# A change to a kernel

A Trainium2 kernel in Tile for eight cores. Each change is traced through the code before it is run; then its result is given, and at the end why.

## The inputs

From the reference program:

~~~python
kernel_name = 'mk_cond_seq_d2_seqx_r2_caf0f7'
~~~

The reference program's inputs, by name, type and shape, before any split over the cores:

~~~text
x: bfloat16 [16, 512, 512]
cond_2048: bfloat16 [16, 1024]
mask_BxS_ff1: bfloat16 [16, 512]
mask_BxSx1_fk1: bfloat16 [16, 512, 1]
L0_cond_norm_w: bfloat16 [512]
L0_cond_norm_b: bfloat16 [512]
L0_cond_q_w: bfloat16 [512, 512]
L0_cond_q_b: bfloat16 [512]
L0_cond_k_w: bfloat16 [512, 512]
L0_cond_k_b: bfloat16 [512]
L0_cond_v_w: bfloat16 [512, 512]
L0_cond_v_b: bfloat16 [512]
L0_cond_emb_w: bfloat16 [1024, 1024]
L0_cond_emb_b: bfloat16 [1024]
L0_cond_sb_norm_w: bfloat16 [512]
L0_cond_sb_norm_b: bfloat16 [512]
L0_cond_out_w: bfloat16 [512, 512]
L0_cond_out_b: bfloat16 [512]
L1_cond_ln_w: bfloat16 [512]
L1_cond_ln_b: bfloat16 [512]
L1_cond_Wq: bfloat16 [512, 512]
L1_cond_bq: bfloat16 [512]
L1_cond_Wk: bfloat16 [512, 512]
L1_cond_bk: bfloat16 [512]
L1_cond_Wv: bfloat16 [512, 512]
L1_cond_bv: bfloat16 [512]
L1_cond_W_emb: bfloat16 [1024, 1024]
L1_cond_b_emb: bfloat16 [1024]
L1_cond_ln2_w: bfloat16 [512]
L1_cond_ln2_b: bfloat16 [512]
L1_cond_W_out: bfloat16 [512, 512]
L1_cond_b_out: bfloat16 [512]
~~~

## The kernel

This version passes the check below.

~~~python
import numpy as np
import concourse.bass as bass
import concourse.tile as tile
from concourse import mybir
from concourse.libnrt import ArmIdentity, get_dma_mask_from_physical
F32 = mybir.dt.float32
BF = mybir.dt.bfloat16
ALU = mybir.AluOpType
ACTF = mybir.ActivationFunctionType
ENG = mybir.EngineType
AX = mybir.AxisListType
P = 128
T = 512
D = 512
NT = 4
KT = 4
H0, L0D = 16, 32
EPS = 1e-5
NB = 2
CORES = 8
def input_shard_spec():
    a = ("core_a", "core_b", "hbm")
    return {
        "x": (a, None, None),
        "cond_2048": (a, None),
        "mask_BxS_ff1": (a, None),
        "mask_BxSx1_fk1": (a, None, None),
    }
def _phys_of_rank(arm, rank):
    want = arm.logical - arm.logical % 8 + rank
    base = int(arm) - int(arm) % 8
    for k in range(base, base + 8):
        other = ArmIdentity(k, n=128)
        if other.logical == want:
            return other.pa
    raise AssertionError("rank not on this chip")
class Kern:
    def __init__(self, tc, ins, outs):
        self.tc, self.nc, self.ins, self.out = tc, tc.nc, ins, outs[0]
    def load(self):
        nc, ins = self.nc, self.ins
        c = self.const
        self.xs = [c.tile([P, NT, D], BF, name=f"x{b}") for b in range(NB)]
        src = [ins["x"][b].rearrange("(t p) d -> p t d", p=P) for b in range(NB)]
        self.W = {}
        for n in ("L0_cond_q_w", "L0_cond_k_w", "L0_cond_v_w", "L0_cond_out_w",
                  "L1_cond_Wq", "L1_cond_Wk", "L1_cond_Wv", "L1_cond_W_out"):
            self.W[n] = c.tile([P, KT, D], BF, name="w_" + n)
        for n in ("L0_cond_emb_w", "L1_cond_W_emb"):
            self.W[n] = c.tile([P, 8, 2 * D], BF, tag="emb", name="w_" + n)
        def ld(eng, n):
            eng.dma_start(out=self.W[n][:], in_=ins[n].rearrange("(k p) o -> p k o", p=P))
        self.rows = [c.tile([32, P], BF, name="rows0"), c.tile([P, P], BF, name="rows1")]
        self.col = {}
        self.nrows = [0, 0]
        def row(eng, i, key, ap, n):
            at = self.nrows[i]
            eng.dma_start(out=self.rows[i][at : at + n, :], in_=ap)
            self.col[key] = (i, at, n)
            self.nrows[i] += n
        def vec(n):
            return ins[n].rearrange("(k p) -> k p", p=P)
        for t in (0, 2):
            nc.sync.dma_start(out=self.xs[0][:, t : t + 2, :], in_=src[0][:, t : t + 2, :])
        for n in ("L0_cond_norm_w", "L0_cond_norm_b", "L0_cond_q_b", "L0_cond_k_b"):
            row(nc.scalar, 0, n, vec(n), 4)
        ld(nc.sync, "L0_cond_q_w")
        row(nc.gpsimd, 0, "mask0", ins["mask_BxS_ff1"].rearrange("b (t p) -> (b t) p", p=P), 8)
        ld(nc.sync, "L0_cond_k_w")
        ld(nc.sync, "L0_cond_v_w")
        self.brow = {}
        def br(eng, n):
            self.brow[n] = c.tile([P, D], BF, name="br_" + n)
            eng.dma_start(out=self.brow[n][:], in_=ins[n].rearrange("(o d) -> o d", o=1).broadcast_to([P, D]))
        br(nc.scalar, "L0_cond_v_b")
        nc.sync.dma_start(out=self.xs[1][:], in_=src[1])
        def rows_late():
            row(nc.sync, 1, "cond", ins["cond_2048"].rearrange("b (k p) -> (b k) p", p=P), 16)
            for n, k in (("L0_cond_sb_norm_w", 4), ("L0_cond_sb_norm_b", 4), ("L0_cond_emb_b", 8),
                         ("L1_cond_ln_w", 4), ("L1_cond_ln_b", 4), ("L1_cond_bq", 4),
                         ("L1_cond_ln2_w", 4), ("L1_cond_ln2_b", 4), ("L1_cond_b_emb", 8)):
                row(nc.sync, 1, n, vec(n), k)
            row(nc.sync, 1, "mask1", ins["mask_BxSx1_fk1"].rearrange("b (t p) o -> (b t) (p o)", p=P), 8)
        def weights_late():
            ld(nc.sync, "L0_cond_emb_w")
            br(nc.sync, "L0_cond_out_b")
            for n in ("L0_cond_out_w", "L1_cond_Wk", "L1_cond_Wv", "L1_cond_Wq"):
                ld(nc.sync, n)
            br(nc.sync, "L1_cond_bv")
            br(nc.sync, "L1_cond_b_out")
            ld(nc.sync, "L1_cond_W_out")
            ld(nc.sync, "L1_cond_W_emb")
        self.rows_late, self.weights_late = rows_late, weights_late
    def consts(self):
        nc, c = self.nc, self.const
        self.ident = c.tile([P, P], BF, name="ident")
        nc.gpsimd.memset(self.ident[:], 0.0)
        nc.gpsimd.affine_select(out=self.ident[:], in_=self.ident[:], compare_op=ALU.not_equal, fill=1.0,
                                base=0, pattern=[[-1, P]], channel_multiplier=1)
        self.ones = c.tile([1, P], BF, name="ones")
        nc.gpsimd.memset(self.ones[:], 1.0)
        self.onec = c.tile([P, 1], BF, name="onec")
        nc.gpsimd.memset(self.onec[:], 1.0)
        self.mhalf = c.tile([P, 8], F32, name="mhalf")
        nc.gpsimd.memset(self.mhalf[:], -0.5)
        self.att_bd = []
        for i in range(NB):
            t = c.tile([P, 4, P], BF, name=f"attbd{i}")
            nc.gpsimd.memset(t[:], 0.0)
            self.att_bd.append(t)
        self.hones = c.tile([P, 2], BF, name="hones")
        nc.gpsimd.memset(self.hones[:], 0.0)
        nc.gpsimd.memset(self.hones[0:64, 0:1], 1.0)
        nc.gpsimd.memset(self.hones[64:128, 1:2], 1.0)
        self.cols = [c.tile([P, P], F32, name=f"cols{i}") for i in range(2)]
    def make_cols(self, i):
        nc, n = self.nc, self.nrows[i]
        pt = self.ps.tile([P, P], BF, tag="g", name=f"pt_rows{i}")
        nc.tensor.transpose(pt[:, :n], self.rows[i][:n, :], self.ident[:n, :n])
        nc.vector.tensor_copy(self.cols[i][:, :n], pt[:, :n])
    def C(self, key, i=None, n=1):
        w, at, cnt = self.col[key]
        if i is None:
            return self.cols[w][:, at : at + cnt]
        return self.cols[w][:, at + i : at + i + n]
    def mask_prep(self, m):
        nc, c = self.nc, self.const
        t = c.tile([P, 8], F32, name="t_" + m)
        nc.vector.tensor_scalar(t[:], self.C(m), -1.0, 1e6, ALU.add, ALU.mult)
        e, w = self.ew[m], self.mw[m]
        nc.scalar.activation(e[:], t[:], ACTF.Exp)
        nc.vector.tensor_tensor(w[:], e[:], self.C(m), ALU.mult)
    def cond_prep(self):
        nc, c = self.nc, self.const
        u = c.tile([P, 16], F32, name="u_c")
        nc.vector.tensor_scalar(u[:], self.C("cond"), 0.5, None, ALU.mult)
        th = c.tile([P, 16], F32, name="th_c")
        nc.scalar.activation(th[:], u[:], ACTF.Tanh)
        nc.vector.scalar_tensor_tensor(self.scT[:], th[:], 1.0, u[:], ALU.add, ALU.mult)
    LAT = 0.17
    INF = 1e9
    def op(self, eng, dur, ready, fn):
        at = ready + self.LAT
        if eng == "T":
            at = max(at, self.tpe)
            self.tpe = at + dur
        else:
            iv = self.busy[eng]
            for a, e in iv:
                if e <= at:
                    continue
                if a - at >= dur:
                    break
                at = max(at, e)
            iv.append((at, at + dur))
            iv.sort()
        self.ops.append((at, len(self.ops), fn))
        return at + dur
    def probe(self, eng, dur, ready):
        at = ready + self.LAT
        for a, e in self.busy[eng]:
            if e <= at:
                continue
            if a - at >= dur:
                break
            at = max(at, e)
        return at + dur
    def take(self, tag):
        pool = self.gslots() if tag == "g" else self.slots[tag]
        i = min(range(len(pool)), key=lambda k: pool[k])
        at = pool[i]
        assert at < self.INF, tag
        pool[i] = self.INF
        return pool, i, at
    def gslots(self):
        if self.att_left == 0 and min(self.slots["sc"]) < min(self.slots["g"]):
            return self.slots["sc"]
        return self.slots["g"]
    def gtile(self, sl, shape, dt, name):
        if sl[0] is self.slots["sc"]:
            return self.tile(self.pss, shape, dt, "sc", name)
        return self.tile(self.ps, shape, dt, "g", name)
    @staticmethod
    def free(slot, at):
        slot[0][slot[1]] = at
    def need(self, *tags):
        for tag in tags:
            while min(self.slots[tag]) >= self.INF:
                yield "t", tag
    def spawn(self, prio, gen):
        self.threads.append([prio, len(self.threads), gen, 0.0, "g", None])
    def advance(self):
        while self.threads:
            best = None
            for th in self.threads:
                prio, n, gen, ready, slot, key = th
                if key is not None and key[0] == "t":
                    ready = min(self.slots[key[1]])
                    if ready >= self.INF:
                        continue
                elif key is not None:
                    if key[1] not in self.done:
                        continue
                    ready = max(ready, self.done[key[1]])
                if slot == "sc":
                    ready = max(ready, sorted(self.slots["sc"])[1])
                elif slot == "g":
                    ready = max(ready, min(self.gslots()))
                k = (0, prio, n) if ready + self.LAT <= self.tpe + 0.02 else (1, ready, prio)
                if best is None or k < best[0]:
                    best = (k, th)
            th = best[1]
            try:
                r = next(th[2])
            except StopIteration:
                self.threads.remove(th)
                continue
            th[3], th[4], th[5] = 0.0, "-", None
            if isinstance(r, tuple) and r[0] in ("w", "t"):
                th[5] = r
            elif isinstance(r, tuple):
                th[3], th[4] = r
            else:
                th[3], th[4] = r, "g"
    def emit(self, lo, hi):
        for at, n, fn in sorted((o for o in self.ops if lo <= o[0] < hi), key=lambda o: o[:2]):
            fn()
    class Lazy:
        def __init__(self, make):
            self.make, self.t = make, None
        def __getitem__(self, k):
            if self.t is None:
                self.t = self.make()
            return self.t[k]
    def tile(self, pool, shape, dt, tag, name, **kw):
        return self.Lazy(lambda: pool.tile(shape, dt, tag=tag, name=name, **kw))
    def wtile(self, shape, dt, tag, name):
        return self.tile(self.work, shape, dt, tag, name, bufs=len(self.slots[tag]))
    def emb(self, L, ready):
        nc, c = self.nc, self.const
        wn, bn, gn, sn = (("L0_cond_emb_w", "L0_cond_emb_b", "L0_cond_sb_norm_w", "L0_cond_sb_norm_b"),
                          ("L1_cond_W_emb", "L1_cond_b_emb", "L1_cond_ln2_w", "L1_cond_ln2_b"))[L]
        yield ready
        sl = self.take("g")
        pe = self.gtile(sl, [P, 8, 2], F32, f"pe{L}")
        rhs = self.scT[:].rearrange("p (b k) -> p k b", b=2)
        def mm(j):
            for k in range(8):
                nc.tensor.matmul(pe[:, j, :], self.W[wn][:, k, j * P : (j + 1) * P], rhs[:, k, :],
                                 start=(k == 0), stop=(k == 7))
        r = max(ready, sl[2])
        for j in range(8):
            r = self.op("T", 0.22, r if j == 0 else 0, lambda j=j: mm(j))
            if j % 2 == 1:
                yield 0.0, "-"
        e = c.tile([P, 8, 2], F32, name=f"e{L}")
        half = c.tile([P, 4, 2], F32, name=f"half{L}")
        G = c.tile([P, 4, 2], F32, name=f"G{L}")
        S = c.tile([P, 4, 2], F32, name=f"S{L}")
        def col(key, n):
            return self.C(key).rearrange("p (j o) -> p j o", o=1).broadcast_to([P, n, 2])
        v = nc.vector
        r = self.op("D", 0.1, r, lambda: v.tensor_tensor(e[:], pe[:], col(bn, 8), ALU.add))
        self.free(sl, r)
        r = self.op("D", 0.08, r, lambda: v.tensor_scalar(half[:], e[:, 0:4, :], 1.0, 0.5, ALU.add, ALU.mult))
        self.op("D", 0.08, r, lambda: v.tensor_tensor(G[:], half[:], col(gn, 4), ALU.mult))
        r = self.op("D", 0.08, r, lambda: v.tensor_tensor(S[:], half[:], col(sn, 4), ALU.mult))
        r = self.op("D", 0.08, r, lambda: v.scalar_tensor_tensor(S[:], e[:, 4:8, :], 0.5, S[:], ALU.mult, ALU.add))
        self.GS[L] = (G, S)
        self.done["emb", L] = r
    def ln(self, src, ts, name, ready):
        nc = self.nc
        n = len(ts)
        yield from self.need("z")
        sl = self.take("z")
        mv = self.tile(self.small, [P, 2, 2], F32, "mv", f"mv_{name}")
        rs = self.tile(self.small, [P, 2], F32, "rs", f"rs_{name}")
        z = self.wtile([P, 2, D], BF, "z", f"z_{name}")
        r = 0
        for i, t in enumerate(ts):
            st = self.tile(self.small, [P, 6], F32, "st", f"st_{name}{t}")
            r1 = self.op("D", 0.6, ready[i], lambda st=st, t=t: nc.vector.bn_stats(st[:], src[:, t, :]))
            r1 = self.op("D", 0.08, r1, lambda st=st, i=i: nc.vector.bn_aggr(mv[:, i, :], st[:]))
            r = max(r, r1)
        def rstd():
            nc.gpsimd.tensor_scalar(rs[:, :n], mv[:, :n, 1], EPS, None, ALU.add)
            nc.gpsimd.tensor_tensor(rs[:, :n], rs[:, :n], self.mhalf[:, 0:n], ALU.pow)
        r = self.op("P", 1.0, r, rstd)
        rz = []
        for i, t in enumerate(ts):
            at = max(r, sl[2])
            e = "P" if self.probe("P", 1.54, at) < self.probe("D", 0.33, at) else "D"
            eng = nc.gpsimd if e == "P" else nc.vector
            rz.append(self.op(e, 1.54 if e == "P" else 0.33, at, lambda i=i, t=t, eng=eng: eng.tensor_scalar(
                z[:, i, :], src[:, t, :], mv[:, i, 0:1], rs[:, i : i + 1], ALU.subtract, ALU.mult)))
        self.rz = (z, sl, max(rz))
    def affine(self, eng, out, in_, w, b):
        nc = self.nc
        if eng == "A":
            nc.scalar.activation(out, in_, ACTF.Identity, scale=w, bias=b)
        else:
            nc.vector.tensor_scalar(out, in_, w, b, ALU.mult, ALU.add)
    def xpose(self, z, zs, n, name, r):
        nc = self.nc
        sl = self.take("g")
        pt = self.gtile(sl, [P, KT, n * P], BF, f"pt_{name}")
        def tr(k):
            for i in range(n):
                nc.tensor.transpose(pt[:, k, i * P : (i + 1) * P], z[:, i, k * P : (k + 1) * P], self.ident[:])
        r = max(r, sl[2])
        ends = []
        for k in range(KT):
            ends.append(self.op("T", 0.07 * n, r if k == 0 else 0, lambda k=k: tr(k)))
        self.free(zs, ends[-1])
        return pt, ends[-1], sl
    def to_xT(self, src, ts, wn, bn, xT, name, ready):
        yield from self.ln(src, ts, name, ready)
        rz = self.rz
        yield rz[2]
        self.to_xT2(rz, ts, wn, bn, xT, name)
    def to_xT2(self, rz, ts, wn, bn, xT, name):
        n, t0 = len(ts), ts[0] * P
        z, zs, r = rz
        pt, end, sl = self.xpose(z, zs, n, name, r)
        r = 0
        da, dd = 0.27 + 0.09 * n, 0.06 + 0.13 * n
        for k in range(KT):
            e = "A" if self.probe("A", da, end) < self.probe("D", dd, end) else "D"
            r = max(r, self.op(e, da if e == "A" else dd, end, lambda k=k, e=e: self.affine(
                e, xT[:, k, t0 : t0 + n * P], pt[:, k, :], self.C(wn, k), self.C(bn, k))))
        self.free(sl, r)
        self.rx = r
    def proj(self, lhs, rhs, n, name, ready, more=None):
        nc = self.nc
        sl = self.take("g")
        pt = self.gtile(sl, [P, 512], F32, name)
        def mm():
            for k in range(KT):
                nc.tensor.matmul(pt[:, :n], lhs(k), rhs(k), start=(k == 0), stop=(k == KT - 1 and more is None))
        idle = max(ready, sl[2]) - max(self.tpe, sl[2] + self.LAT) - 0.3
        if n == 512 and idle > 0.5:
            w = self.W["L0_cond_q_w"]
            def keep():
                for i in range(min(8, int(idle / 0.27))):
                    nc.tensor.matmul(pt[:, :n], self.ident[:], w[:, 0, :n], start=True, stop=True)
            self.op("T", idle, sl[2], keep)
        end = self.op("T", 0.06 + 1.03 * n / 512, max(ready, sl[2]), mm)
        if more is not None:
            end = self.op("T", 0.27, more[1], lambda: more[0](pt))
        return pt, end, sl
    def front0(self, b):
        nc = self.nc
        yield from self.need("xT")
        xs_, qs, ks, vs = (self.take(t) for t in ("xT", "QT", "KT", "V"))
        xT = self.wtile([P, KT, T], BF, "xT", f"xT0_{b}")
        QT = self.wtile([P, 4, T], BF, "QT", f"QT{b}")
        KTt = self.wtile([P, 4, T], BF, "KT", f"KT{b}")
        V = self.wtile([P, NT, H0, 33], BF, "V", f"V0_{b}")
        self.q0[b] = (QT, KTt, V, qs, ks, vs)
        rx = 0
        zs = []
        for ts in ([0, 1], [2, 3]):
            yield from self.ln(self.xs[b], ts, f"a{b}{ts[0]}", [2.5 + 0.4 * (t // 2) for t in ts] if b == 0 else [10.5, 10.5])
            zs.append(self.rz)
        if b == 0:
            sl = self.take("g")
            self.free(sl, self.op("D", 0.4, 5.5, self.prep0))
        for ts, rz in zip(([0, 1], [2, 3]), zs):
            yield rz[2]
            self.to_xT2(rz, ts, "L0_cond_norm_w", "L0_cond_norm_b", xT, f"a{b}{ts[0]}")
            rx = max(rx, self.rx)
        def ew(t):
            nc.gpsimd.tensor_copy(V[:, t, :, 32:33], self.ew["mask0"][:, b * 4 + t : b * 4 + t + 1].rearrange("p (a o) -> p a o", a=1).broadcast_to([P, H0, 1]))
        def qk(g):
            for i, (dst, wn, bn) in enumerate(((QT, "L0_cond_q_w", "L0_cond_q_b"), (KTt, "L0_cond_k_w", "L0_cond_k_b"))):
                yield max(rx, 7.8 + 1.7 * i)
                pq, end, sl = self.proj(lambda k, wn=wn: self.W[wn][:, k, g * P : (g + 1) * P], lambda k: xT[:, k, :], T, f"pq{b}{g}", max(rx, 7.8 + 1.7 * i))
                e = "A" if self.probe("A", 0.57, end) < self.probe("D", 0.66, end) else "D"
                def evac(e=e, dst=dst, pq=pq, bn=bn):
                    if e == "A":
                        nc.scalar.activation(dst[:, g, :], pq[:], ACTF.Identity, bias=self.C(bn, g))
                    else:
                        nc.vector.tensor_scalar(dst[:, g, :], pq[:], self.C(bn, g), None, ALU.add)
                r = self.op(e, 0.57 if e == "A" else 0.66, end, evac)
                self.free(sl, r)
                self.done["qk", b, g] = max(r, self.done.get(("q", b, g), 0))
                if i == 0:
                    self.done["q", b, g] = r
                    del self.done["qk", b, g]
        def v(t):
            yield from self.need("bm")
            s = self.mw["mask0"][:, b * 4 + t : b * 4 + t + 1]
            bs = self.take("bm")
            bm = self.wtile([P, D], BF, "bm", f"bm0_{b}{t}")
            rb = self.op("P", 0.14, 7.5, lambda: ew(t))
            rb = self.op("P", 1.54, max(bs[2], 9.7), lambda: nc.gpsimd.tensor_scalar(bm[:], self.brow["L0_cond_v_b"][:], s, None, ALU.mult))
            rw = max(rx, 11.2)
            yield rw
            pv, end, sl = self.proj(lambda k: xT[:, k, t * P : (t + 1) * P], lambda k: self.W["L0_cond_v_w"][:, k, :], T, f"pv{b}{t}", rw)
            r = self.op("D", 0.66, max(end, rb), lambda: nc.vector.scalar_tensor_tensor(
                V[:, t, :, 0:32], pv[:].rearrange("p (h l) -> p h l", h=H0), s,
                bm[:].rearrange("p (h l) -> p h l", h=H0), ALU.mult, ALU.add))
            self.free(sl, r)
            self.free(bs, r)
            self.done["v", b, t] = r
            self.rv = end
        yield from qk(0)
        for t in range(NT):
            yield from v(t)
            if t == 1:
                yield from qk(1)
        for g in range(2, 4):
            yield from qk(g)
        self.free(xs_, self.tpe)
    def att0(self, b):
        nc = self.nc
        yield "w", ("qk", b, 0)
        QT, KTt, V, qs, ks, vs = self.q0[b]
        yield from self.need("y")
        ysl = self.take("y")
        y = self.wtile([P, NT, D], BF, "y", f"y0_{b}")
        self.y0[b] = (y, ysl)
        pend = []
        def av(half, g, prs, r):
            sl = self.take("g")
            py = self.gtile(sl, [P, 2, 4, 33], F32, f"py{b}{g}{half}")
            def mm():
                for j in range(2):
                    for rr in range(4):
                        for mt in range(NT):
                            nc.tensor.matmul(py[:, j, rr, :], prs[mt // 2][0][:, rr, mt % 2, j * P : (j + 1) * P], V[:, mt, 4 * g + rr, :],
                                             start=(mt == 0), stop=(mt == NT - 1))
            end = self.op("T", 0.9, max(r, sl[2]), mm)
            for pr, ps in prs:
                self.free(ps, end)
            rd = self.rcp[b][:, (half * 4 + g) * 8 : (half * 4 + g) * 8 + 8].rearrange("p (j r o) -> p j r o", j=2, o=1)
            e = self.op("D", 0.12, end, lambda: nc.vector.reciprocal(rd, py[:, :, :, 32:33]))
            e = self.op("D", 0.34, e, lambda: nc.vector.tensor_tensor(
                y[:, half * 2 : half * 2 + 2, g * P : (g + 1) * P].rearrange("p j (r l) -> p j r l", r=4),
                py[:, :, :, 0:32], rd.broadcast_to([P, 2, 4, 32]), ALU.mult))
            self.free(sl, e)
            if g == 3:
                self.done["y0", b, half] = e
            return end
        for half in range(2):
            q0 = half * 256
            for g in range(4):
                if half == 0:
                    yield "w", ("qk", b, g)
                rq = self.done["qk", b, g]
                prs, r = [], 0
                for mp in range(2):
                    yield from self.need("pr")
                    yield max(rq, min(self.slots["pr"])), "sc"
                    yield from self.need("pr")
                    psl = self.take("pr")
                    pr = self.tile(self.pp, [P, 4, 2, 256], BF, "probs", f"probs{b}{g}{half}{mp}")
                    prs.append((pr, psl))
                    s0, s1 = self.take("sc"), self.take("sc")
                    sc = [self.tile(self.pss, [P, 2, 2, 256], F32, "sc", f"sc{b}{g}{half}{mp}{i}") for i in range(2)]
                    def mm(mp=mp, sc=sc, g=g, q0=q0):
                        for j in range(2):
                            mt = 2 * mp + j
                            for rr in range(4):
                                rows = slice(32 * rr, 32 * rr + 32)
                                nc.tensor.matmul(sc[rr // 2][:, rr % 2, j, :], KTt[rows, g, mt * P : (mt + 1) * P], QT[rows, g, q0 : q0 + 256], start=True, stop=True)
                    end = self.op("T", 0.65, max(rq, s0[2], s1[2]), mm)
                    for i, sl in enumerate((s0, s1)):
                        r = self.op("A", 0.905, max(end, psl[2]), lambda i=i, pr=pr, sc=sc: nc.scalar.activation(
                            pr[:, 2 * i : 2 * i + 2, :, :], sc[i][:], ACTF.Exp))
                        self.free(sl, r)
                    if mp == 0 and pend:
                        if half == 0 and g == 1:
                            yield "w", ("v", b, 3)
                        p = pend.pop()
                        ra = max(p[3], self.done["v", b, 3])
                        yield ra
                        av(p[0], p[1], p[2], ra)
                pend.append((half, g, prs, r))
        p = pend.pop()
        yield p[3]
        end = av(*p)
        for sl in (qs, ks, vs):
            self.free(sl, end)
        self.att_left -= 1
    def post(self, L, b, y, ry, xb, dst, ts, name):
        nc = self.nc
        wn = ("L0_cond_out_w", "L1_cond_W_out")[L]
        n = len(ts)
        yield from self.ln(y, ts, f"p{name}", ry)
        z, zs, r = self.rz
        yield "w", ("emb", L)
        r = max(r, self.done["emb", L])
        G, S = self.GS[L]
        yield from self.need("hT", "th")
        yield r
        yield from self.need("hT", "th")
        hs, ths = self.take("hT"), self.take("th")
        pt, end, sl = self.xpose(z, zs, n, f"p{name}", r)
        hT = self.wtile([P, KT, 2 * P], BF, "hT", f"hT{name}")
        th = self.wtile([P, KT, 2 * P], BF, "th", f"th{name}")
        w = n * P
        rr = []
        for k in range(KT):
            da, dd = 0.27 + 0.09 * n, 0.06 + 0.13 * n
            e = "A" if self.probe("A", 2 * da, end) < self.probe("D", dd, end) else "D"
            rd = self.op(e, da if e == "A" else dd, max(end, hs[2]), lambda k=k, e=e: self.affine(
                e, hT[:, k, :w], pt[:, k, :], G[:, k, b : b + 1], S[:, k, b : b + 1]))
            ra = self.op("A", 0.27 + 0.09 * n, max(end, ths[2]), lambda k=k: nc.scalar.activation(
                th[:, k, :w], pt[:, k, :], ACTF.Tanh, scale=G[:, k, b : b + 1], bias=S[:, k, b : b + 1]))
            rr.append(max(ra, rd))
        self.free(sl, max(rr))
        r = 0
        for kk in (0, 2):
            r = max(r, self.op("D", 0.06 + 0.27 * n, max(rr[kk : kk + 2]), lambda kk=kk: nc.vector.scalar_tensor_tensor(
                th[:, kk : kk + 2, :w], th[:, kk : kk + 2, :w], 1.0, hT[:, kk : kk + 2, :w], ALU.add, ALU.mult)))
        self.free(hs, r)
        for i, t in enumerate(ts):
            yield r
            at = max(r, self.tpe) + 1.3
            byact = self.probe("A", 0.49, at + 0.25) < self.probe("D", 0.62, at)
            xr = self.xready[L, b]
            po, end, sl = self.proj(lambda k, i=i: th[:, k, i * P : (i + 1) * P], lambda k: self.W[wn][:, k, :], 512, f"po{name}{t}", r,
                                    (lambda po, t=t: nc.tensor.matmul(po[:], self.ident[:], xb[:, t, :], start=False, stop=True), xr) if byact else None)
            if byact:
                e = self.op("A", 0.49, end, lambda po=po, t=t: nc.scalar.copy(dst[:, t, :], po[:]))
            else:
                e = self.op("D", 0.62, max(end, xr), lambda po=po, t=t: nc.vector.tensor_tensor(dst[:, t, :], po[:], xb[:, t, :], ALU.add))
            self.free(sl, e)
            self.done["x", L, b, t] = e
        self.free(ths, end)
    def addbias(self, src, bn, ts, dst, r):
        e = r
        for t in ts:
            e = self.op("P", 1.11, r, lambda t=t: self.nc.gpsimd.tensor_tensor(dst[:, t, :], src[:, t, :], self.brow[bn][:], ALU.add))
        return e
    def mid(self, b, ts):
        nc = self.nc
        half = ts[-1] // 2
        yield "w", ("y0", b, half)
        if b not in self.x1:
            self.x1[b] = self.wtile([P, NT, D], BF, "x1", f"x1_{b}")
        x1 = self.x1[b]
        r = self.done["y0", b, half]
        self.xready[0, b] = max(self.xready.get((0, b), 0), self.addbias(self.xs[b], "L0_cond_out_b", ts, self.xs[b], 26.0))
        y, ysl = self.y0[b]
        yield from self.post(0, b, y, [r] * len(ts), self.xs[b], x1, ts, f"0{b}{ts[0]}")
        if ts[-1] == 3:
            self.free(ysl, self.tpe)
        if b not in self.st:
            yield from self.need("xT", "KT", "QT", "V")
            st = self.st[b] = {}
            for k, tag, shape in (("xT", "xT", [P, KT, T]), ("EK", "KT", [P, NT, D]), ("EQ", "QT", [P, 4, T]), ("V", "V", [P, NT, 4, 129])):
                st[k] = self.wtile(shape, BF, tag, f"{k}1_{b}")
                st["s", k] = self.take(tag)
        st = self.st[b]
        rs = max(st["s", k][2] for k in ("xT", "EK", "EQ", "V"))
        xT, EK, V, EQ = st["xT"], st["EK"], st["V"], st["EQ"]
        rx1 = [max(self.done["x", 0, b, t], rs) for t in ts]
        yield from self.to_xT(x1, ts, "L1_cond_ln_w", "L1_cond_ln_b", xT, f"l1{b}{ts[0]}", rx1)
        rx = self.rx
        self.xready[1, b] = max(self.xready.get((1, b), 0), self.addbias(x1, "L1_cond_b_out", ts, x1, rx))
        n, t0 = len(ts) * P, ts[0] * P
        for t in ts:
            s = self.mw["mask1"][:, b * 4 + t : b * 4 + t + 1]
            yield rx
            pk, end, sl = self.proj(lambda k, t=t: xT[:, k, t * P : (t + 1) * P], lambda k: self.W["L1_cond_Wk"][:, k, :], 512, f"pk1{b}{t}", rx)
            e1 = self.op("A", 0.48, end, lambda pk=pk, t=t: nc.scalar.activation(EK[:, t, :], pk[:], ACTF.Exp))
            self.free(sl, e1)
            yield rx
            self.op("P", 0.14, max(rs, rx - 3.0), lambda t=t: nc.gpsimd.tensor_copy(
                V[:, t, :, 128:129], self.ew["mask1"][:, b * 4 + t : b * 4 + t + 1].rearrange("p (a o) -> p a o", a=1).broadcast_to([P, 4, 1])))
            pv, end, sl = self.proj(lambda k, t=t: xT[:, k, t * P : (t + 1) * P], lambda k: self.W["L1_cond_Wv"][:, k, :], 512, f"pv1{b}{t}", rx,
                                    (lambda pv: nc.tensor.matmul(pv[:], self.ones[0:1, :], self.brow["L1_cond_bv"][0:1, :], start=False, stop=True), 0))
            byact = self.probe("A", 0.52, end) < self.probe("D", 0.66, end)
            def evac(pv=pv, t=t, s=s, byact=byact):
                src = pv[:].rearrange("p (h l) -> p h l", h=4)
                if byact:
                    nc.scalar.activation(V[:, t, :, 0:128], src, ACTF.Copy, scale=s)
                else:
                    nc.vector.tensor_scalar(V[:, t, :, 0:128], src, s, None, ALU.mult)
            e2 = self.op("A" if byact else "D", 0.52 if byact else 0.66, end, evac)
            self.free(sl, e2)
            self.done["kv1", b, t] = max(e1, e2)
        rf = 0
        for g in range(4):
            yield rx
            pq, end, sl = self.proj(lambda k, g=g: self.W["L1_cond_Wq"][:, k, g * P : (g + 1) * P], lambda k: xT[:, k, t0 : t0 + n], n, f"pq1{b}{g}", rx)
            e = self.op("A", 0.27 + 0.09 * len(ts), end, lambda pq=pq, g=g: nc.scalar.activation(
                EQ[:, g, t0 : t0 + n], pq[:, :n], ACTF.Exp, bias=self.C("L1_cond_bq", g)))
            self.free(sl, e)
            rf = max(rf, e)
        st["left"] = st.get("left", NT) - len(ts)
        if st["left"] == 0:
            self.free(st["s", "xT"], end)
        yield rf
        sl = self.take("g")
        pd = self.gtile(sl, [P, 8 * len(ts)], F32, f"pd{b}{ts[0]}")
        def dens():
            for i, t in enumerate(ts):
                for q in range(4):
                    nc.tensor.matmul(pd[:, 8 * i + 2 * q : 8 * i + 2 * q + 2], EQ[:, q, t * P : (t + 1) * P], self.hones[:], start=True, stop=True)
        end = self.op("T", 0.28 * len(ts), max(rf, sl[2]), dens)
        at = 64 + 8 * ts[0]
        rf = self.op("D", 0.1, end, lambda: nc.vector.reciprocal(self.rcp[b][:, at : at + 8 * len(ts)], pd[:]))
        self.free(sl, rf)
        for t in ts:
            self.done["f1", b, t] = rf
    def l1(self, b):
        nc = self.nc
        for t in range(NT):
            yield "w", ("kv1", b, t)
        st, bd = self.st[b], self.att_bd[b]
        r0 = max(self.done["kv1", b, t] for t in range(NT))
        e, rks = 0, []
        for q2 in range(2):
            yield r0
            sl = self.take("g")
            pa = self.gtile(sl, [P, 2, 129], F32, f"pa{b}{q2}")
            def mm(pa=pa, q2=q2):
                for j in range(2):
                    q = q2 * 2 + j
                    for t in range(NT):
                        nc.tensor.matmul(pa[:, j, :], st["EK"][:, t, q * P : (q + 1) * P], st["V"][:, t, q, :], start=(t == 0), stop=(t == NT - 1))
            end = self.op("T", 0.55, max(r0, sl[2]), mm)
            rk = self.rcp[b][:, 96 + 2 * q2 : 98 + 2 * q2].rearrange("p (j o) -> p j o", o=1)
            r1 = self.op("D", 0.1, end, lambda rk=rk, pa=pa: nc.vector.reciprocal(rk, pa[:, :, 128:129]))
            rks.append(r1)
            def bdw(hh, rk=rk, pa=pa, q2=q2):
                s = slice(64 * hh, 64 * hh + 64)
                nc.vector.tensor_tensor(bd[s, q2 * 2 : q2 * 2 + 2, 64 * hh : 64 * hh + 64], pa[s, :, 64 * hh : 64 * hh + 64],
                                        rk[s, :, :].broadcast_to([64, 2, 64]), ALU.mult)
            r2 = self.op("D", 0.21, r1, lambda f=bdw: f(0))
            r2 = max(r2, self.op("D", 0.21, r1, lambda f=bdw: f(1)))
            self.free(sl, r2)
            e = max(e, r2)
        for k in ("EK", "V"):
            self.free(st["s", k], end)
        self.done["bd", b] = e
        c = self.const
        rcp = self.rcp[b]
        cnt = [c.tile([P, 1], BF, name=f"cnt{b}{i}") for i in range(2)]
        flag = c.tile([1, 1], mybir.dt.int32, name=f"flag{b}")
        def count(i, w, r):
            ok = c.tile([P, w.stop - w.start], F32, name=f"ok{b}{i}")
            r = self.op("D", 0.15, r, lambda: nc.vector.tensor_scalar(ok[:], rcp[:, w], LO, None, ALU.is_ge))
            return self.op("D", 0.25, r, lambda: nc.vector.scalar_tensor_tensor(
                ok[:], rcp[:, w], HI, ok[:], ALU.is_le, ALU.mult, accum_out=cnt[i][:]))
        for t in range(NT):
            yield "w", ("f1", b, t)
        rq = max(self.done["f1", b, t] for t in range(NT))
        rc = max(count(1, slice(96, 100), max(rks)), count(0, slice(0, 96), rq))
        yield rc
        sl = self.take("g")
        pc = self.gtile(sl, [1, 1], F32, f"pc{b}")
        def total():
            for i in range(2):
                nc.tensor.matmul(pc[:], cnt[i][:], self.onec[:], start=(i == 0), stop=(i == 1))
        r = self.op("T", 0.1, max(rc, sl[2]), total)
        r = self.op("D", 0.1, r, lambda: nc.vector.tensor_scalar(flag[:], pc[:], NOK, None, ALU.is_lt))
        at = max(r, e, self.xready[1, b]) + 0.35
        for g in "DAP":
            self.busy[g].append((at, at + 0.5))
            self.busy[g].sort()
        self.tpe = max(self.tpe, at + 0.5)
        self.ops.append((r0, len(self.ops), lambda: self.tc.mark_branch_hint_location(
            f"guard{b}", "LikelyTaken", engines=[ENG.PE, ENG.DVE, ENG.Activation, ENG.Pool])))
        self.ops.append((at, len(self.ops), lambda: self.guard(b, flag)))
        self.free(sl, at + 0.5)
        self.done["ok", b] = at + 0.5
    def last(self, b, ts):
        nc = self.nc
        yield "w", ("ok", b)
        st, bd, x1, r0 = self.st[b], self.att_bd[b], self.x1[b], self.done["ok", b]
        if b not in self.y1:
            yield from self.need("y")
            if b not in self.y1:
                ysl = self.take("y")
                self.y1[b] = (self.wtile([P, NT, D], BF, "y", f"y1_{b}"), ysl)
        y, ysl = self.y1[b]
        ry = []
        for t in ts:
            r = 0
            for q2 in range(2):
                yield max(r0, ysl[2])
                sl = self.take("g")
                py = self.gtile(sl, [P, 2, P], F32, f"py1{b}{t}{q2}")
                def mm(py=py, t=t, q2=q2):
                    for j in range(2):
                        q = q2 * 2 + j
                        nc.tensor.matmul(py[:, j, :], st["EQ"][:, q, t * P : (t + 1) * P], bd[:, q, :], start=True, stop=True)
                end = self.op("T", 0.15, max(r0, sl[2], ysl[2]), mm)
                at = 64 + 8 * t + 4 * q2
                rq = self.rcp[b][:, at : at + 4].rearrange("p (q h o) -> p q h o", q=2, o=1)
                e = self.op("D", 0.34, end, lambda py=py, rq=rq, t=t, q2=q2: nc.vector.tensor_tensor(
                    y[:, t, q2 * 256 : q2 * 256 + 256].rearrange("p (q h l) -> p q h l", q=2, h=2),
                    py[:].rearrange("p q (h l) -> p q h l", h=2), rq.broadcast_to([P, 2, 2, 64]), ALU.mult))
                self.free(sl, e)
                r = max(r, e)
            ry.append(r)
        st["left2"] = st.get("left2", NT) - len(ts)
        if st["left2"] == 0:
            self.free(st["s", "EQ"], end)
        yield from self.post(1, b, y, ry, x1, x1, ts, f"1{b}{ts[0]}")
        st["left3"] = st.get("left3", NT) - len(ts)
        if st["left3"] == 0:
            self.free(ysl, self.tpe)
    def guard(self, b, flag):
        nc = self.nc
        bad = nc.values_load(flag[0:1, 0:1], min_val=0, max_val=1, skip_runtime_bounds_check_because="a comparison result")
        with self.tc.If(bad > 0, preferred_fallthrough_block=True, label=f"guard{b}"):
            with self.tc.tile_pool(name=f"slow{b}", bufs=1) as sp:
                self.slow(b, sp)
    def slow(self, b, sp):
        nc, v, W, ds, tc = self.nc, self.nc.vector, self.W, bass.ds, self.tc
        cnt = [0]
        def ps(shape, dt=F32):
            cnt[0] += 1
            return self.ps.tile(shape, dt, tag="g", name=f"sp{b}_{cnt[0]}")
        def sb(shape, dt, tag):
            cnt[0] += 1
            return sp.tile(shape, dt, tag=tag, name=f"ss{b}_{cnt[0]}")
        def col(key, i):
            w, at, n = self.col[key]
            return self.cols[w][:, ds(i + at, 1)]
        def ln(src):
            mv, st, rs = sb([P, 2], F32, "mv"), sb([P, 6], F32, "st"), sb([P, 1], F32, "rs")
            v.bn_stats(st[:], src)
            v.bn_aggr(mv[:], st[:])
            nc.gpsimd.tensor_scalar(rs[:], mv[:, 1:2], EPS, None, ALU.add)
            nc.gpsimd.tensor_tensor(rs[:], rs[:], self.mhalf[:, 0:1], ALU.pow)
            z = sb([P, D], BF, "z")
            v.tensor_scalar(z[:], src, mv[:, 0:1], rs[:, 0:1], ALU.subtract, ALU.mult)
            return z
        def xpose(z, dst, w, c):
            pt = ps([P, KT, P], BF)
            for k in range(KT):
                nc.tensor.transpose(pt[:, k, :], z[:, k * P : (k + 1) * P], self.ident[:])
            if w is None:
                v.tensor_copy(dst, pt[:])
                return
            for k in range(KT):
                v.tensor_scalar(dst(k), pt[:, k, :], w(k), c(k), ALU.mult, ALU.add)
        def mask_row(ap):
            raw = sb([P, T], BF, "pw")
            nc.sync.dma_start(out=raw[:], in_=ap.broadcast_to([P, T]))
            m = sb([P, T], F32, "mrow")
            v.tensor_scalar(m[:], raw[:], -1.0, 1e6, ALU.add, ALU.mult)
            return m
        def value(xT, w, br, m):
            V = sb([P, NT, D], BF, "V")
            with tc.For_i(0, NT, 1) as t:
                pv = ps([P, D])
                for k in range(KT):
                    nc.tensor.matmul(pv[:], xT[:, k, ds(t * P, P)], W[w][:, k, :], start=(k == 0), stop=(k == KT - 1))
                s = sb([P, 1, D], F32, "s")
                v.tensor_tensor(s[:, 0, :], pv[:], self.brow[br][:], ALU.add)
                v.tensor_scalar(V[:, ds(t, 1), :], s[:], col(m, t + b * 4), None, ALU.mult)
            return V
        def softmax_rows(s):
            mx, dn = sb([P, 1], F32, "mx"), sb([P, 1], F32, "dn")
            v.tensor_reduce(mx[:], s[:], axis=AX.X, op=ALU.max)
            v.tensor_scalar(s[:], s[:], mx[:, 0:1], None, ALU.subtract)
            p = sb([P, T], BF, "pw")
            nc.scalar.activation(p[:], s[:], ACTF.Exp)
            v.tensor_reduce(dn[:], p[:], axis=AX.X, op=ALU.add)
            v.reciprocal(dn[:], dn[:])
            return p, dn
        def normed(src, w, c):
            xT = sb([P, KT, T], BF, "xT")
            with tc.For_i(0, NT, 1) as t:
                xpose(ln(src[:, ds(t * D, D)]), lambda k: xT[:, k, ds(t * P, P)], lambda k: self.C(w, k), lambda k: self.C(c, k))
            return xT
        x = sb([P, NT * D], BF, "x")
        nc.sync.dma_start(out=x[:].rearrange("p (t d) -> p t d", t=NT), in_=self.ins["x"][b].rearrange("(t p) d -> p t d", p=P))
        xT = normed(x, "L0_cond_norm_w", "L0_cond_norm_b")
        V = value(xT, "L0_cond_v_w", "L0_cond_v_b", "mask0")
        mrow = mask_row(self.ins["mask_BxS_ff1"][b : b + 1, :])
        y = sb([P, NT, D], BF, "EK")
        hm = sb([P, 4], F32, "hm")
        nc.gpsimd.memset(hm[:], 0.0)
        for r in range(4):
            nc.gpsimd.memset(hm[32 * r : 32 * r + 32, r : r + 1], 1.0)
        qT, kT = sb([P, T], BF, "qT"), sb([P, T], BF, "kT")
        with tc.For_i(0, 4, 1) as g:
            for dst, wn, bn in ((qT, "L0_cond_q_w", "L0_cond_q_b"), (kT, "L0_cond_k_w", "L0_cond_k_b")):
                pq = ps([P, T])
                for k in range(KT):
                    nc.tensor.matmul(pq[:], W[wn][:, k, ds(g * P, P)], xT[:, k, :], start=(k == 0), stop=(k == KT - 1))
                v.tensor_scalar(dst[:], pq[:], col(bn, g), None, ALU.add)
            with tc.For_i(0, 4, 1) as r:
                with tc.For_i(0, NT, 1) as t:
                    qt = sb([P, P], BF, "qt")
                    v.tensor_scalar(qt[:], qT[:, ds(t * P, P)], hm[:, ds(r, 1)], None, ALU.mult)
                    sc = ps([P, T])
                    nc.tensor.matmul(sc[:], qt[:], kT[:], start=True, stop=True)
                    s = sb([P, T], F32, "s")
                    v.tensor_tensor(s[:], sc[:], mrow[:], ALU.add)
                    p, dn = softmax_rows(s)
                    pT = sb([P, KT, P], BF, "pT")
                    xpose(p, pT[:], None, None)
                    py = ps([P, 1, 32])
                    for k in range(KT):
                        nc.tensor.matmul(py[:, 0, :], pT[:, k, :], V[:, k, ds(g * P + r * 32, 32)], start=(k == 0), stop=(k == KT - 1))
                    v.tensor_scalar(y[:, ds(t, 1), ds(g * P + r * 32, 32)], py[:], dn[:, 0:1], None, ALU.mult)
        G, S = self.GS[0]
        yf = y[:].rearrange("p t d -> p (t d)")
        with tc.For_i(0, NT, 1) as t:
            hT = sb([P, KT, P], BF, "hT")
            xpose(ln(yf[:, ds(t * D, D)]), lambda k: hT[:, k, :], lambda k: G[:, k, b : b + 1], lambda k: S[:, k, b : b + 1])
            th = sb([P, KT, P], BF, "pT")
            nc.scalar.activation(th[:], hT[:], ACTF.Tanh)
            v.scalar_tensor_tensor(th[:], th[:], 1.0, hT[:], ALU.add, ALU.mult)
            po = ps([P, D])
            for k in range(KT):
                nc.tensor.matmul(po[:], th[:, k, :], W["L0_cond_out_w"][:, k, :], start=(k == 0), stop=(k == KT - 1))
            s = sb([P, D], F32, "s")
            v.tensor_tensor(s[:], po[:], self.brow["L0_cond_out_b"][:], ALU.add)
            v.tensor_tensor(x[:, ds(t * D, D)], s[:], x[:, ds(t * D, D)], ALU.add)
        xT = normed(x, "L1_cond_ln_w", "L1_cond_ln_b")
        bo = self.brow["L1_cond_b_out"][:].rearrange("p (o d) -> p o d", o=1)
        v.tensor_tensor(self.x1[b][:, :, :], x[:].rearrange("p (t d) -> p t d", t=NT), bo.broadcast_to([P, NT, D]), ALU.add)
        V = value(xT, "L1_cond_Wv", "L1_cond_bv", "mask1")
        mrow = mask_row(self.ins["mask_BxSx1_fk1"][b].rearrange("t o -> o t"))
        EK = sb([P, NT, D], BF, "EK")
        with tc.For_i(0, 4, 1) as g:
            pk = ps([P, T])
            for k in range(KT):
                nc.tensor.matmul(pk[:], W["L1_cond_Wk"][:, k, ds(g * P, P)], xT[:, k, :], start=(k == 0), stop=(k == KT - 1))
            s = sb([P, T], F32, "s")
            v.tensor_tensor(s[:], pk[:], mrow[:], ALU.add)
            p, dn = softmax_rows(s)
            v.tensor_scalar(p[:], p[:], dn[:, 0:1], None, ALU.mult)
            xpose(p, EK[:, :, ds(g * P, P)], None, None)
        bq = sb([P, D], BF, "qT")
        nc.sync.dma_start(out=bq[:], in_=self.ins["L1_cond_bq"].rearrange("(o d) -> o d", o=1).broadcast_to([P, D]))
        bd = self.att_bd[b][:].rearrange("p q l -> p (q l)")
        with tc.For_i(0, 4, 1) as q:
            pa = ps([P, P])
            for t in range(NT):
                nc.tensor.matmul(pa[:], EK[:, t, ds(q * P, P)], V[:, t, ds(q * P, P)], start=(t == 0), stop=(t == NT - 1))
            for hh in range(2):
                rows = slice(64 * hh, 64 * hh + 64)
                v.tensor_copy(bd[rows, ds(q * P + 64 * hh, 64)], pa[rows, rows])
        with tc.For_i(0, NT, 1) as t:
            pq = ps([P, D])
            for k in range(KT):
                nc.tensor.matmul(pq[:], xT[:, k, ds(t * P, P)], W["L1_cond_Wq"][:, k, :], start=(k == 0), stop=(k == KT - 1))
            s = sb([P, 8, 64], F32, "s")
            v.tensor_tensor(s[:], pq[:].rearrange("p (h l) -> p h l", h=8), bq[:].rearrange("p (h l) -> p h l", h=8), ALU.add)
            mx, dn = sb([P, 8, 1], F32, "mx8"), sb([P, 8, 1], F32, "dn8")
            v.tensor_reduce(mx[:, :, 0], s[:], axis=AX.X, op=ALU.max)
            v.tensor_tensor(s[:], s[:], mx[:].broadcast_to([P, 8, 64]), ALU.subtract)
            nc.scalar.activation(s[:], s[:], ACTF.Exp)
            v.tensor_reduce(dn[:, :, 0], s[:], axis=AX.X, op=ALU.add)
            v.reciprocal(dn[:], dn[:])
            p = sb([P, D], BF, "pw")
            v.tensor_tensor(p[:].rearrange("p (h l) -> p h l", h=8), s[:], dn[:].broadcast_to([P, 8, 64]), ALU.mult)
            xpose(p, self.st[b]["EQ"][:, :, ds(t * P, P)], None, None)
        v.memset(self.rcp[b][:, 64:96], 1.0)
    def send(self, cc, si, b, ts):
        tc, nc = self.tc, self.nc
        res, recv = self.res[b], self.recv[si]
        t0, n = ts[0], len(ts)
        sem = cc.sems[si]
        ov = self.out.rearrange("(r b) t d -> b r t d", b=NB)
        for arm in tc.SwitchCoreId([ENG.Pool, ENG.SP], n=128):
            rank = arm.logical % 8
            dst = _phys_of_rank(arm, 0)
            if rank == 0:
                inc = 0
                for r in range(1, 8):
                    src = _phys_of_rank(arm, r)
                    inc += bin(get_dma_mask_from_physical(src.phys, dst.phys)).count("1")
                if not self.waited:
                    cc.wait_entry_barrier(synchronizes=[recv[:]])
                cc.wait_inc(sem, inc, acquire=[recv[:]])
                rows = slice(t0 * P, (t0 + n) * P)
                nc.sync.dma_start(out=ov[b, 0, rows, :].rearrange("(t p) d -> p t d", p=P), in_=res[:, t0 : t0 + n, :])
                nc.sync.dma_start(out=ov[b, 1:8, rows, :], in_=recv[:])
            else:
                cc.remote_dma(recv[rank - 1].rearrange("(t p) d -> p t d", p=P), res[:, t0 : t0 + n, :], remote_sem=sem, pid=dst.pnc,
                              routing_id=dst.rid, dma_engine_mask=get_dma_mask_from_physical(arm.pa.phys, dst.phys))
        self.waited = True
    def run(self):
        tc, nc = self.tc, self.nc
        with tc.tile_pool(name="const", bufs=1) as self.const, \
             tc.tile_pool(name="work", bufs=2) as self.work, \
             tc.tile_pool(name="pp", bufs=5) as self.pp, \
             tc.tile_pool(name="small", bufs=8) as self.small, \
             tc.tile_pool(name="dram", bufs=1, space=bass.MemoryType.DRAM) as dram, \
             tc.tile_pool(name="pss", bufs=3, space=bass.MemoryType.PSUM) as self.pss, \
             tc.tile_pool(name="ps", bufs=2, space=bass.MemoryType.PSUM) as self.ps:
            self.ry, self.x1, self.st, self.y0, self.y1, self.q0, self.xready = {}, {}, {}, {}, {}, {}, {}
            self.GS = {}
            self.ew, self.mw = ({m: self.const.tile([P, 8], F32, name=f"{k}_{m}") for m in ("mask0", "mask1")} for k in ("ew", "mw"))
            self.busy = {e: [] for e in "DAP"}
            self.ops = []
            self.slots = {k: [0.0] * n for k, n in dict(g=2, sc=3, pr=5, z=4, hT=3, th=3, y=3, xT=2, QT=3, KT=3, V=3, bm=2, x1=2).items()}
            self.done, self.threads, self.tpe, self.att_left = {}, [], 0.0, NB
            self.tiles = [[[0, 1], [2, 3]], [[0, 1], [2, 3]]]
            sets = [(0, [0, 1]), (0, [2, 3]), (1, [0]), (1, [1]), (1, [2]), (1, [3])]
            self.recv = [dram.tile([7, len(ts) * P, D], BF, name=f"recv{i}") for i, (b, ts) in enumerate(sets)]
            self.rcp = [self.const.tile([P, 100], F32, name=f"rcp{b}") for b in range(NB)]
            self.waited = False
            with tc.collective(replica_groups=[list(range(8))], shared_outs=[r[:] for r in self.recv], sems=len(sets)) as cc:
                self.load()
                self.consts()
                self.rows_late()
                self.weights_late()
                def prep0():
                    self.make_cols(0)
                    self.mask_prep("mask0")
                self.prep0 = prep0
                pw = self.ps.tile([P, 512], F32, tag="g", name="pwarm")
                for i in range(26):
                    nc.tensor.matmul(pw[:, 0:128], self.ident[:], self.ident[:], start=True, stop=True)
                def setup():
                    yield 20.0
                    def prep():
                        self.make_cols(1)
                        self.mask_prep("mask1")
                        self.cond_prep()
                    self.scT = self.const.tile([P, 16], BF, name="scT")
                    sl = self.take("g")
                    r = self.op("T", 0.1, max(20.0, sl[2]), prep)
                    self.free(sl, r + 0.4)
                    yield from self.emb(0, 27.0)
                    yield from self.emb(1, self.tpe + 16.0)
                self.spawn(2, self.front0(0))
                self.spawn(0, self.att0(0))
                self.spawn(3, self.front0(1))
                self.spawn(1, self.att0(1))
                self.spawn(4, setup())
                for b in range(NB):
                    for ts in self.tiles[b]:
                        self.spawn(5 + b, self.mid(b, ts))
                    self.spawn(5 + b, self.l1(b))
                    for ts in self.tiles[b] if b == 0 else [[t] for t in range(NT)]:
                        self.spawn(5 + b + 0.1 * ts[0], self.last(b, ts))
                self.advance()
                self.res = self.x1
                for i, (b, ts) in enumerate(sets):
                    self.op("P", 0.4, max(self.done["x", 1, b, t] for t in ts), lambda i=i, b=b, ts=ts: self.send(cc, i, b, ts))
                with tc.manual_schedule(engines={ENG.PE, ENG.DVE, ENG.Activation, ENG.Pool}):
                    self.emit(0, 1e9)
                if PRINT:
                    import collections
                    for e in "DAP":
                        print(e, round(sum(b - a for a, b in self.busy[e]), 1))
                    print("model end", max(o[0] for o in self.ops), {k: round(v, 1) for k, v in self.done.items() if k[0] in ("x", "y0", "qk", "bd", "emb")})
PRINT = False
LO, HI = 1e-20, 1e20
NOK = 100 * P - 0.5
def kernel(tc, ins, outs):
    Kern(tc, ins, outs).run()
~~~

## The check

Each version is built for the chip and then run in the instruction-level simulator with its race detector on. The run must end, and the outputs must be finite and agree with the reference within bounds. A version can fail by a data race, a semaphore race, a deadlock, NaN or inf, wrong values, a read of memory that it has not written, or a refusal by the build. The simulator fills memory that was never written with NaN and refuses most reads of bytes that still belong to an earlier tile. Tile gives a tile its slot at its first write; tiles of one tag take their slots in the order in which the code first writes them, while other ready work may be reordered; a deadlock over slots is found when the kernel is built.

## Change 1, to the kernel above

~~~diff
--- before.py
+++ after.py
@@ -934,10 +934,10 @@
                 self.spawn(4, setup())
                 for b in range(NB):
                     for ts in self.tiles[b]:
-                        self.spawn(5 + b, self.mid(b, ts))
-                    self.spawn(5 + b, self.l1(b))
+                        self.spawn(5 - 0.5 * b, self.mid(b, ts))
+                    self.spawn(5 - 0.5 * b, self.l1(b))
                     for ts in self.tiles[b] if b == 0 else [[t] for t in range(NT)]:
-                        self.spawn(5 + b + 0.1 * ts[0], self.last(b, ts))
+                        self.spawn(6 + b + 0.1 * ts[0], self.last(b, ts))
                 self.advance()
                 self.res = self.x1
                 for i, (b, ts) in enumerate(sets):
~~~

### Trace

1. The diff has two hunk sites, all spawn priorities. `mid(b)` and `l1(b)`: `5 + b` becomes `5 - 0.5 * b`, so b=0 stays at 5 and b=1 moves from 6 to 4.5. `last(b)`: `5 + b + 0.1*ts[0]` becomes `6 + b + 0.1*ts[0]`, so b=0 goes from 5, 5.2 to 6, 6.2 and b=1 from 6..6.3 to 7..7.3. No instruction, shape, index or semaphore is edited. The pick order in `advance` changes, hence the modelled times and the emission order of ops over tags g, sc, z, hT, th, y, xT, QT, KT, V.

2. Where priority enters: `k = (0, prio, n) if ready + self.LAT <= self.tpe + 0.02 else (1, ready, prio)`. Threads waiting on `("w", key)` are skipped until `done` has the key, so no consumer is traced before its producer. Does `advance` run out of eligible threads? The holders must be checked.

3. Tag z, 4 slots. `post` takes z inside `ln`, then does `yield "w", ("emb", L)`. Worst case: both mid(0) and both mid(1) hold z until emb 0. `emb` needs only a g slot, has priority 4, still ahead of 4.5, and wakes by time. front0's z slots are freed at `xpose`. No cycle there. A `last` may hold z while waiting for hT/th; a holder of th needs only g to reach `self.free(ths, end)`. That chain ends.

4. Tags g and resumed threads: after a "t" yield, `th[4]` is "-", so g is not tested before `take("g")`. Only `emb` keeps g over a yield, and emb(1) follows emb(0), so one of two slots remains. The assertion `at < self.INF` holds.

5. The unguarded double entry: `if b not in self.st: yield from self.need("xT", "KT", "QT", "V")`. If a mid(1) thread slept here, its twin could enter as well. xT has 2 slots: front0(0), front0(1), st0, st1. mid(1) starts after y0 half 0 of b=1, which needs qk(1,3), and front0(1) frees xT in that same final step. QT, KT and V have 3 slots: q0(0), q0(1), st0; st1 needs att0(0) ended. att0(0) has priority 0 against att0(1)'s 1, and the two share ACT, about 29 us each from 32 exps of 0.905. Neither priority changed, and mid(1) waits on the latter's half. The `need` therefore should find free slots.

6. Tag y, 3 slots: y0(0), y0(1), one y1. A fourth comes when mid(0) `[2, 3]` passes `free(ysl)`. mid(0) waits on no `last`. `last` rechecks `if b not in self.y1` after the need. Either y1 may come first; each holder finishes without the other.

7. Does reordered emission break a physical slot? Reused slots are gated by times: z by `sl[2]`, hT by `hs[2]`, th by `ths[2]`, st by `rs`, py1 by `ysl[2]`; each free is the end of the last reader, so `emit` sorts that reader earlier. mv and rs are not modelled but have 8 buffers against 4 z slots. x1 has 2 tiles for 2 buffers.

8. Data order around the guard: `slow` writes x1, att_bd, EQ and rcp. `at = max(r, e, self.xready[1, b]) + 0.35` follows all their main-path writers, and `last` waits for `("ok", b)`. The sends sort after `done["x", 1, b, t]`. In-place `addbias` of xs[1] starts no earlier than 26.0, after front0(1)'s reads near 10.5.

9. Guard and PSUM: `slow` allocates tag g inside the If. Could both g slots be written before `at` and evacuated after it? When pc takes g, its slot was free before its write, so at most the other straddles, and `slow` uses one g tile at a time. With `att_left == 0`, pc may take sc; then both g slots could be late. That needs ACT/DVE backlog beyond pc, flag and 0.35, about 0.9 us. mid(1) now competes with l1(0), so such a backlog is conceivable, yet the flag's own DVE ops wait in the same backlog. The printed lines do not establish it.

10. Forecast: dependencies are re-traced from the new order and slots remain time-gated. The riskiest point is guard(0)'s g tiles amid mid(1)'s evacuations, closed for g by pc's own slot; only the sc case leaves a possible slot deadlock. A pass is expected.

Verdict before the run: it passes the check (chance of passing: 76 in 100).

### Result

The version deadlocked.

~~~text
concourse.bass_interp.DeadlockException: Deadlock detected!
Tile sp0_7_2704 (needed by I-2676, BassTileConditionalBlock from kernel.py::711) is waiting for a slot of tag 'g' of pool 'ps' (bufs=2); only 1 of that tag's slots is held (by py1111_2659), but this control-flow block can't start until as many are free as its body uses.
If the tiles on a line above must be live at the same time, raise bufs= for their tag or give some of them another tag.
Core 0, ins I-3014, InstBNStatsAggregate from kernel.py::283 deadlocked waiting for instruction I-2676, BassTileConditionalBlock from kernel.py::711 to start in instruction I-3014
Core 0, ins I-3016, InstMatmult from kernel.py::691 deadlocked waiting for instruction I-2676, BassTileConditionalBlock from kernel.py::711 to start in instruction I-3016
Core 0, ins I-3017, InstMatmult from kernel.py::691 deadlocked waiting for instruction I-3016, InstMatmult from kernel.py::691 to start in instruction I-3017
Core 0, ins I-3018, InstTensorTensor from kernel.py::695 deadlocked waiting for instruction I-3014, InstBNStatsAggregate from kernel.py::283 to start in instruction I-3018
Core 0, ins I-3020, InstMatmult from kernel.py::691 deadlocked waiting for instruction I-2976, InstTensorCopy from kernel.py::844 to complete in instruction I-3020
Core 0, ins I-3020, InstMatmult from kernel.py::691 deadlocked waiting for instruction I-3010, InstTensorCopy from kernel.py::740 to complete in instruction I-3020
Core 0, ins I-3020, InstMatmult from kernel.py::691 deadlocked waiting for instruction I-2975, InstTensorCopy from kernel.py::844 to complete in instruction I-3020
Core 0, ins I-3020, InstMatmult from kernel.py::691 deadlocked waiting for instruction I-2887, InstMatmult from kernel.py::738 to start in instruction I-3020
Core 0, ins I-3020, InstMatmult from kernel.py::691 deadlocked waiting for instruction I-2766, InstMatmult from kernel.py::789 to start in instruction I-3020
[cut]
~~~

## Trying a fix

Tile `sp0_7_2704` belongs to `slow(0)`, inside block I-2676 from line 711. Its body needs both `g` slots free, while `py1111_2659` (`last`, b=1, t=1, q2=1) holds one; so the claim in step 9 that one straddling tile is harmless fails. Change 1 lets `l1(1)` run ahead of `l1(0)`, so `last(1)` is traced before guard 0. Its matmul precedes `at`, since `total` follows every placed PE op. Its DVE evacuation can start after `at`, because `at = max(r, e, self.xready[1, b]) + 0.35` never looks at it, while the short flag ops fit earlier gaps. `emit` then puts that evacuation behind the block that needs its slot. One repair is to place the guard after the last modelled free of both `g` slots. This one line serves both guards and keeps the priorities.

~~~diff
--- before.py
+++ after.py
@@ -659,5 +659,5 @@
         r = self.op("T", 0.1, max(rc, sl[2]), total)
         r = self.op("D", 0.1, r, lambda: nc.vector.tensor_scalar(flag[:], pc[:], NOK, None, ALU.is_lt))
-        at = max(r, e, self.xready[1, b]) + 0.35
+        at = max([r, e, self.xready[1, b]] + [s for s in self.slots["g"] if s < self.INF]) + 0.35
         for g in "DAP":
             self.busy[g].append((at, at + 0.5))
~~~

Each finite entry of `slots["g"]` is the end of that slot's last reader, so every earlier evacuation sorts before the guard. The infinite entry, if any, is the slot of `pc`, whose flag read precedes `at`; `emb` at priority 4 cannot be overtaken by `l1` while it holds its slot. Later PE ops start at `at + 0.5`. The later guard shifts subsequent picks, so a different slot order could still expose a second fault, but the other tags remain time-gated. Chance of passing: 85 in 100.

The patched version passed the check.

The pass confirms that holding the guard back until the modelled `g` frees removes the deadlock; the patched version was not run on a chip. It cures the fault and keeps the changed priorities. The forecast's "Each finite entry" is too wide: `self.free(sl, at + 0.5)` and setup's `self.free(sl, r + 0.4)` record later times than a last reader's end.

## Why change 1 failed

The rule comes from the message: a control-flow block cannot start until as many slots of a tag are free as its body uses. An evacuation ordered behind the block therefore withholds a slot that the block needs before it starts, and `manual_schedule` keeps the DVE order that `emit` wrote.

The kernel before the change has the same `at`. Its `r` takes in the free time of the slot that `pc` reuses, but nothing in it reads the free time of the other `g` slot. There b=0 led at 5 against 6; likely only the resulting modelled times kept tiles from straddling.

On a chip. The build stops while the instructions are being ordered, so no program exists and nothing reaches a chip.

The trace in hindsight. Step 9 asked the right question and closed it wrongly: "at most the other straddles, and `slow` uses one g tile at a time". It counted the tiles live at one time, but the block waits beforehand for the slots that its whole body uses, so one straddling tile suffices, whether pc sits in g or sc. Step 10 repeats the error in "closed for g by pc's own slot; only the sc case leaves a possible slot deadlock": pc's slot does nothing for the other one.

Step 9's backlog argument, "the flag's own DVE ops wait in the same backlog", is also false. `op` fills gaps (`if a - at >= dur: break`), so the 0.1 flag op can fit where a 0.34 evacuation cannot. Appending the guard to `busy` moves no op that is already recorded.

Step 7's "each free is the end of the last reader" is too wide, though this did no harm: `self.free(ysl, self.tpe)` records the PE time after `post`, not the end of the last read of `y`.

Step 9 considered only mid(1)'s evacuations. Step 1 recorded the reordering, but no step traced guard(1) and `last(1)` ahead of guard(0). Comparing `at` with the free times of the `g` slots, the terms that the patched version adds, would have exposed the hole before the run.

To carry over. When a priority change moves other work around a control-flow block in a manually ordered schedule, check for each tag that as many slots as the tiles first written in its body use will be free at the block, with the evacuations that release them ordered before it. One tile straddling it is enough if the body uses every slot of that tag.
